# A change to a kernel

A Trainium2 kernel in Tile. Each change is traced through the code before it is run; then its result is given, and at the end why.

## The inputs

From the reference program:

~~~python
kernel_name = 'mk_pixart_seq_d2_seqx_r4_bf32a9'
~~~

The reference program's inputs, by name, type and shape:

~~~text
x: float32 [8, 512, 256]
cond_1024: float32 [8, 256]
ctx_768: float32 [8, 64, 192]
L0_xcond_adaln_w: float32 [2304, 256]
L0_xcond_adaln_b: float32 [2304]
L0_xcond_qn_w: float32 [16]
L0_xcond_qn_b: float32 [16]
L0_xcond_kn_w: float32 [16]
L0_xcond_kn_b: float32 [16]
L0_xcond_ca_in_w: float32 [768, 256]
L0_xcond_ca_in_b: float32 [768]
L0_xcond_ca_out_w: float32 [256, 256]
L0_xcond_ca_out_b: float32 [256]
L0_xcond_cond_w: float32 [256, 192]
L0_xcond_cond_b: float32 [256]
L0_xcond_w1: float32 [1024, 256]
L0_xcond_w3: float32 [1024, 256]
L0_xcond_w2: float32 [256, 1024]
L1_xcond_ln1_w: float32 [256]
L1_xcond_ln1_b: float32 [256]
L1_xcond_g1_w: float32 [256, 256]
L1_xcond_g1_b: float32 [256]
L1_xcond_b1_w: float32 [256, 256]
L1_xcond_b1_b: float32 [256]
L1_xcond_ln2_w: float32 [256]
L1_xcond_ln2_b: float32 [256]
L1_xcond_g2_w: float32 [256, 256]
L1_xcond_g2_b: float32 [256]
L1_xcond_b2_w: float32 [256, 256]
L1_xcond_b2_b: float32 [256]
L1_xcond_sa_wq: float32 [256, 1024]
L1_xcond_sa_wkv: float32 [256, 2048]
L1_xcond_sa_wo: float32 [1024, 256]
L1_xcond_sa_bo: float32 [256]
L1_xcond_ca_lnc_w: float32 [192]
L1_xcond_ca_lnc_b: float32 [192]
L1_xcond_ca_wq: float32 [256, 1024]
L1_xcond_ca_wkv: float32 [192, 2048]
L1_xcond_ca_wo: float32 [1024, 256]
L1_xcond_ca_bo: float32 [256]
L1_xcond_ff_w1: float32 [256, 1024]
L1_xcond_ff_b1: float32 [1024]
L1_xcond_ff_w2: float32 [1024, 256]
L1_xcond_ff_b2: float32 [256]
~~~

## The kernel

This version passes the check below. Parts that the changes do not touch are left out, as marked.

~~~python
from contextlib import ExitStack
import numpy as np
import concourse.bass as bass
import concourse.tile as tile
from concourse import mybir
from concourse.masks import make_identity
from concourse._compat import with_exitstack
F32 = mybir.dt.float32
I32 = mybir.dt.int32
AF = mybir.ActivationFunctionType
ALU = mybir.AluOpType
AX = mybir.AxisListType
ENG = mybir.EngineType
B, N, D, H, T, CD, FF = 8, 512, 256, 16, 64, 192, 1024
P = 128
NT = N // P
EPS0, EPS1 = 1e-6, 1e-5
HD0, HD1 = D // H, 64
DX = D + HD0
NPAIR = H // 2
# ... lines 21 to 29 left out
SH_SA, SC_SA, G_SA, SH_CA, SC_CA, G_CA, SH_FF, SC_FF, G_FF = (i * D for i in range(9))
# ... lines 31 to 34 left out
        self.before, self.after = [], []
def run_blocks(blocks, beside=None):
    beside = dict(beside or {})
    for fn in beside.pop(-1, []):
# ... lines 39 to 41 left out
        for lead, fn in bl.before:
            early.setdefault(max(i - lead, 0), []).append(fn)
        for lag, fn in bl.after:
# ... lines 45 to 47 left out
        for fn in early.get(i, []):
# ... lines 49 to 55 left out
        for fn in (*late.get(i, []), *beside.get(i, [])):
            fn()
        i += 1
def fast_path(ctx: ExitStack, tc: tile.TileContext, a: dict, out: bass.AP):
    nc = tc.nc
    const = ctx.enter_context(tc.tile_pool(name="const", bufs=1))
    xpool = ctx.enter_context(tc.tile_pool(name="xpool", bufs=1))
    small = ctx.enter_context(tc.tile_pool(name="small", bufs=4))
    dram = ctx.enter_context(tc.tile_pool(name="dram", bufs=2, space=bass.MemoryType.DRAM))
    psum = ctx.enter_context(tc.tile_pool(name="psum", bufs=2, space=bass.MemoryType.PSUM))
    turns, extra = [0], []
    def bank_s():
        return psum.tile([P, 2, 512], F32, tag="S", name="ps_S", bufs=2)
    def bank_o():
        return psum.tile([P, 512], F32, tag="O", name="ps_O", bufs=1)
    def bank_d():
        return psum.tile([P, 512], F32, tag="D", name="ps_D", bufs=1)
    def bank_x():
        turns[0] += 1
        n = turns[0] % (2 + len(extra))
        if n < len(extra):
            return extra[n]()
        return psum.tile([P, 512], F32, tag="X", name="ps_X", bufs=2)
    extra.append(bank_d)
    def mm(o, lhsT, rhs, start=True, stop=True):
        nc.tensor.matmul(o, lhsT, rhs, start=start, stop=stop)
    ident = const.tile([P, P], F32, name="ident")
# ... lines 83 to 91 left out
    chk = const.tile([P, 2, 128], F32, name="chk")
# ... lines 93 to 97 left out
    def col(name):
        lo, hi = _COLS[name]
        return cols[:, lo:hi]
    def row(name):
        lo, hi = _ROWS[name]
        return rows[:, lo:hi]
# ... lines 104 to 109 left out
    xs = [xpool.tile([P, NT, D], F32, name=f"x{b}") for b in range(B)]
# ... lines 111 to 122 left out
    ctxzT = const.tile([96, 2, B * T], F32, name="ctxzT")
# ... lines 124 to 127 left out
    def rstd_of(var, n, eps):
        r = small.tile([P, 64], F32, tag="rstd", name="rstd")
        nc.vector.tensor_scalar_add(r[:, :n], var, eps)
        nc.gpsimd.tensor_tensor(r[:, :n], r[:, :n], mhalf[:, :n], ALU.pow)
        return r
    def layernorm(dst, src, eps, parts=NT, width=D):
        st = small.tile([P, NT, 6], F32, tag="st", name="st")
        mv = small.tile([P, NT, 2], F32, tag="mv", name="mv")
        for t in range(parts):
            nc.vector.bn_stats(st[:, t, :], src[:, t, :])
            nc.vector.bn_aggr(mv[:, t, :], st[:, t, :])
        r = rstd_of(mv[:, :parts, 1], parts, eps)
# ... lines 140 to 145 stand in the diff
    w_q0 = keep0.tile([P, 2, D], F32, name="w_q0")
    w_o0 = keep0.tile([P, 2, D], F32, name="w_o0")
    kb0 = keep0.tile([P, 2, B, 2, T], F32, name="kb0")
    vb0 = keep0.tile([P, B, NPAIR, 2, HD0], F32, name="vb0")
    qk_cols = keep0.tile([P, 2], F32, name="qk_cols")
    modd = dram.tile([B, 9 * D], F32, name="modd")
    sa0 = l0.enter_context(ExitStack())
    wk = sa0.enter_context(tc.tile_pool(name="sa0", bufs=2, side="right"))
    hs = [wk.tile([P, NT, H, 32], F32, name=f"h{i}", bufs=1) for i in range(2)]
    sp_stack = ExitStack()
    sp = sp_stack.enter_context(tc.tile_pool(name="setup", bufs=1))
    cT = sp.tile([P, 2, B], F32, name="cT")
    adaw = sp.tile([P, 2, 9 * D], F32, name="adaw")
    scT = sp.tile([P, 2, B], F32, name="scT")
    sc32 = sp.tile([P, 2, 32], F32, name="sc32")
    c32 = sp.tile([P, 2, 32], F32, name="c32")
    sc0 = sp.tile([P, 2, P], F32, name="sc0")
    mod = sp.tile([P, 768], F32, name="mod")
    gb = sp.tile([P, D], F32, name="gb")
    ctxT = sp.tile([96, 2, B * T], F32, name="ctxT")
    condw = sp.tile([96, 2, D], F32, name="condw")
    wk0 = sp.tile([P, 2, D], F32, name="wk0")
# ... lines 168 to 173 stand in the diff
        load_k(ctxT, a["ctxT"], 96)
        load_k(condw, a["cond_wT"], 96)
        for j in range(4):
            nc.sync.dma_start(gb[32 * j : 32 * j + B, :], a["gb_b"][:, D * j : D * j + D].to_broadcast([B, D]))
        nc.sync.dma_start(ctx_in, a["ctx"].rearrange("(t p) d -> p t d", p=P))
# ... lines 179 to 183 left out
        load_k(w_q0, a["wqT"])
        load_k(w_o0, a["woT"])
# ... lines 186 to 194 stand in the diff
    nc.sync.dma_start(cT, a["cT"].rearrange("(k p) b -> p k b", p=P))
    for k in range(2):
        nc.scalar.dma_start(adaw[:, k, 0 : 2 * D], a["adaln_wT"][k * P : (k + 1) * P, 0 : 2 * D])
    for t in range(NT):
        nc.sync.dma_start(xs[0][:, t, :], a["x"][0][t * P : (t + 1) * P, :])
    nc.vector.memset(mod, 0.0)
    nc.vector.memset(gb, 0.0)
    nc.gpsimd.memset(hs[0][:, :, :, HD0 + 1 : 32], 0.0)
    nc.gpsimd.memset(hs[0][:, :, :, HD0 : HD0 + 1], 1.0)
    nc.gpsimd.memset(sc32, 0.0)
    nc.gpsimd.memset(c32, 0.0)
# ... lines 206 to 211 left out
    nc.scalar.activation(scT, cT, AF.Tanh, scale=0.5)
# ... lines 213 to 222 left out
        ps = bank_x()
# ... lines 224 to 230 left out
    def modulation_end():
        ps = bank_x()
# ... lines 233 to 238 left out
    def modulation_columns():
        ps = bank_x()
        for c in range(4):
            nc.tensor.transpose(ps[:, c * P : (c + 1) * P], mod[:, c * P : (c + 1) * P], ident)
# ... lines 243 to 247 left out
    kvT = sp.tile([P, 2, B * T], F32, name="kvT")
    def context0(m):
        ps = bank_x()
        for kc in range(2):
            mm(ps, condw[:, kc, m * P : (m + 1) * P], ctxT[:, kc, :], kc == 0, kc == 1)
        nc.vector.tensor_scalar_add(kvT[:, m, :], ps, col("condb")[:, m : m + 1])
    def keys0(m):
# ... lines 255 to 263 stand in the diff
            mm(ps[:, :D], kvT[:, kc, t * P : (t + 1) * P], wv0[:, kc, :], kc == 0, kc == 1)
        pv = ps[:, :D].rearrange("p (h e d) -> p h e d", e=2, d=HD0)
        bv = row("bv").rearrange("p (h e d) -> p h e d", e=2, d=HD0)
        for i in range(2):
            r = slice(T * i, T * i + T)
# ... lines 269 to 275 stand in the diff
            for j in range(4):
                mm(ps[32 * j : 32 * j + 32, :D], c32[:, k, :], gbw[:, k, D * j : D * j + D], k == 0, k == 1)
        nc.vector.tensor_tensor(gb, ps[:, :D], gb, ALU.add)
    def modulation1_columns():
        ps = bank_x()
        for k in range(2):
            nc.tensor.transpose(ps[:, k * P : (k + 1) * P], gb[:, k * P : (k + 1) * P], ident)
        nc.vector.tensor_copy(gbT.rearrange("p (j k) b -> p k j b", j=4),
                              ps[:, :D].rearrange("p (k j r) -> p k j r", k=2, j=4)[:, :, :, 0:B])
    def modulation1_end():
        for (am, bm, lo, w, wb) in ((a1, b1, 0, "ln1w", "ln1b"), (a2, b2, 4, "ln2w", "ln2b")):
            for k in range(2):
                nc.vector.tensor_scalar(am[:, k, :], gbT[:, lo + k, :], 1.0, col(w)[:, k : k + 1],
                                        ALU.add, ALU.mult)
                nc.vector.tensor_scalar(bm[:, k, :], gbT[:, lo + k, :], 1.0, col(wb)[:, k : k + 1],
# ... lines 291 to 303 stand in the diff
        hT = pool.tile([P, 2, N], F32, tag="hT", name="hT", bufs=bufs)
        for k in range(2):
            ps = bank_x()
            for t in range(NT):
# ... lines 308 to 313 stand in the diff
        return z
    def add_row(b, r):
        nc.gpsimd.tensor_tensor(xs[b], xs[b], r[:, None, :].to_broadcast([P, NT, D]), ALU.add)
    def project_tile(ps, j, lhsT, w, nk, t):
        for k in range(nk):
            mm(ps[:, j * D : (j + 1) * D], lhsT(k)[:, t * P : (t + 1) * P], w[:, k, :], k == 0, k == nk - 1)
    def project_out(qp, lhsT, w, nk, take):
        ps = bank_x()
        for j in range(2):
            project_tile(ps, j, lhsT, w, nk, 2 * qp + j)
        take(qp, ps.rearrange("p (j d) -> p j d", j=2))
    def add_to(b):
        def take(qp, ps):
            x = xs[b][:, 2 * qp : 2 * qp + 2, :]
            nc.vector.tensor_tensor(x, ps, x, ALU.add)
        return take
    def add_gated(pool, b, gate):
        def take(qp, ps):
            tmp = pool.tile([P, 2, D], F32, tag="tmp", name="tmp", bufs=1)
            nc.vector.tensor_tensor(tmp, ps, gate[:, None, :].to_broadcast([P, 2, D]), ALU.mult)
            x = xs[b][:, 2 * qp : 2 * qp + 2, :]
            nc.vector.tensor_tensor(x, x, tmp, ALU.add)
        return take
# ... lines 337 to 341 left out
    def at(i, fn):
        beside.setdefault(max(i, -1), []).append(fn)
    CYCLE = H + 2
    X0, X1 = 9, 13
    def batch1(b):
        s = {}
        base = CYCLE * b
# ... lines 349 to 362 stand in the diff
                                        shift[:, None].to_broadcast([P, NT, H, HD0]), ALU.add)
        def first_modulated(c, par=None):
            lv = parts(s["ln"], c, par)
            n = lv.shape[2]
            hv = s["hv"][:, :, 8 * c : 8 * c + 8] if par is None else s["hv"][:, :, 8 * c + par : 8 * c + 8 : 2]
# ... lines 368 to 370 left out
            nc.vector.tensor_tensor(hv, lv, sh, ALU.add)
# ... lines 372 to 374 left out
        def head_centre(c, par=None):
            hv = s["hv"][:, :, 8 * c : 8 * c + 8] if par is None else s["hv"][:, :, 8 * c + par : 8 * c + 8 : 2]
            sh = [P, NT, hv.shape[2]]
            mean = small.tile(sh, F32, tag=f"mean{sh[2]}", name="mean", bufs=2)
            nc.vector.tensor_reduce(mean, hv, AX.X, ALU.add)
# ... lines 380 to 429 left out
        def group_back(g):
# ... lines 431 to 444 left out
            if g == 3:
                at_, x = s["attn"], xs[b]
                gate = s["bc"][:, None, 2 * D : 3 * D].to_broadcast([P, NT, D])
                nc.gpsimd.tensor_tensor(at_, at_, gate, ALU.mult)
                nc.gpsimd.tensor_tensor(x, x, at_, ALU.add)
        n = 0
        for g in range(4):
            for kt in range(NT):
                while n in (X0, X1):
                    n += 1
                i = base + n
                blocks[i] = block(g, kt)
                if g == 0 and kt == 0:
# ... lines 458 to 464 stand in the diff
                            head_var(0, 0)
                            head_scale(0, 0, nc.vector)
# ... lines 467 to 472 stand in the diff
                        at(1, lambda: head_scale(0, 1))
                        at(2, lambda: first_modulated(1))
# ... lines 475 to 483 stand in the diff
                            at(i - 5, lambda c=c: head_var(c))
# ... lines 485 to 490 left out
                n += 1
# ... lines 492 to 501 stand in the diff
        def turn():
            s["hT"] = transposed(wk2, s["z"], b, modT[:, 2:4, :], modT[:, 0:2, :])
        def queries(c):
            ps = bank_x()
            for k in range(2):
                mm(ps, w_q0[:, k, c * P : (c + 1) * P], s["hT"][:, k, :], k == 0, k == 1)
            s[c] = q = wk2.tile([P, N], F32, tag="q0", name="q0", bufs=2)
            nc.vector.tensor_scalar_add(q, ps, col("bq")[:, c : c + 1])
        def block(c):
            def score():
                pss = [bank_s() for _ in range(2)]
                for j in range(4):
                    r = slice(32 * j, 32 * j + 32)
                    mm(pss[j // 2][:, j % 2, :], kb0[r, c, b, :, :].rearrange("p e t -> p (e t)"), s[c][r, :])
                for u in range(2):
                    s["p", c, u] = p = wk.tile([P, 2, N], F32, tag="p", name="p", bufs=4)
                    nc.scalar.activation(p, pss[u], AF.Exp, scale=HD0 ** -0.5)
            def value():
# ... lines 520 to 528 left out
                den = wk2.tile([P, N], F32, tag="den", name="den", bufs=1)
# ... lines 530 to 533 left out
                s["rec", c] = rec = wk2.tile([P, 8 * N // P], F32, tag="rec", name="rec", bufs=2)
                nc.sync.dma_start(rec, flat(dd))
            return Block([score], [value])
        def inverse(c):
            rec = s["rec", c]
            nc.vector.reciprocal(rec, rec)
            s["rb", c] = rb = wk2.tile([P, N], F32, tag="rb", name="rb", bufs=1)
            rd = dram.tile([4, 2, N], F32, tag="rec0", name="rec0")
            nc.sync.dma_start(flat(rd), rec)
            check(rec)
# ... lines 544 to 553 stand in the diff
            at(base + n + 5, lambda c=c: scaled(c))
        for qp in range(2):
            at(base + CYCLE + 1 + qp, lambda qp=qp: project_out(qp, lambda k: s["oT", k], w_o0, 2,
# ... lines 557 to 567 stand in the diff
            if f == 0:
                s["hid"] = wk3.tile([P, 8, N], F32, tag="hid", name="hid", bufs=1)
            fs = slice(f * P, (f + 1) * P)
            pss = []
            for w in (w_1, w_3):
# ... lines 573 to 575 left out
                pss.append(ps)
            t = wk3.tile([P, N], F32, tag="t", name="t")
            nc.scalar.activation(t, pss[0], AF.Tanh, scale=0.5)
            nc.vector.scalar_tensor_tensor(t, t, 1.0, pss[0], ALU.add, ALU.mult)
            nc.vector.tensor_tensor(s["hid"][:, f, :], pss[1], t, ALU.mult)
        def down(t):
            qp, j = divmod(t, 2)
            if j == 0:
                s["ps"] = bank_x()
# ... lines 585 to 592 stand in the diff
            at(base + 16 + t, lambda t=t: down(t))
# ... lines 594 to 620 stand in the diff
        t1 = wk.tile([P, N], F32, tag="t1", name="t1")
        t2 = wk.tile([P, N], F32, tag="t2", name="t2")
# ... lines 623 to 627 left out
        nc.gpsimd.tensor_tensor(dst, t1, t2, ALU.add)
    kv1_stack = ExitStack()
    kv1 = {}
    def open_keys1():
        kv1["pool"] = pool = kv1_stack.enter_context(tc.tile_pool(name="kv1", bufs=2))
        kv1["w"] = w = pool.tile([96, 2, H * HD1], F32, name="w_ck", bufs=1)
        load_k(w, a["ca_wk2"], 96)
        for n in ("rope_c", "rope_s2"):
            kv1[n] = t = pool.tile([P, T], F32, name=f"t_{n}", bufs=1)
            nc.sync.dma_start(t, a[n][:, 0:T])
    def keys1(p):
# ... lines 639 to 645 stand in the diff
        nc.sync.dma_start(k_d[:, p], kv1[p].rearrange("p (b t) -> p b t", b=B))
    wk2 = wk3 = w_1 = w_3 = w_2 = None
    wpool = nk = rope_c = rope_s = w_sq = w_sk = w_sv = w_so = ready = None
    def open_cross():
        nonlocal wk2
        sp_stack.close()
        wk2 = l0.enter_context(tc.tile_pool(name="ca0", bufs=2))
        open_keys1()
    def open_ff():
        nonlocal wk3, w_1, w_3, w_2
        kv1_stack.close()
        wk3 = l0.enter_context(tc.tile_pool(name="ff0", bufs=2))
        w_1, w_3, w_2 = (wk3.tile([P, k, n // k], F32, tag=name, name=name, bufs=1)
# ... lines 659 to 661 left out
    def open_block1():
        nonlocal wpool, nk, rope_c, rope_s, w_sq, w_sk, w_sv, w_so
        sa0.close()
        wpool = ctx.enter_context(tc.tile_pool(name="wpool", bufs=5, side="right"))
        nk = ctx.enter_context(tc.tile_pool(name="nk", bufs=1, side="right"))
# ... lines 667 to 671 left out
    def first_norm():
        nonlocal ready
        ready = normed(nk, 0, EPS1)
        add_row(0, row("sabo"))
    def first_turn():
        nonlocal ready
# ... lines 678 to 692 stand in the diff
    extra.clear()
    cross = {}
    kvs = []
    def kv_first():
        w = wpool.tile([P, 2, NPAIR, 2, T], F32, tag="w4", name="kv", bufs=1)
        kvs.append((w[:, 0], w[:, 1]))
# ... lines 699 to 708 left out
        cross.update(v=load_w("ca_wvp", 1, 96), o=load_w("ca_wo", 2), q=load_w("ca_wq2", 0),
                     s=load_table("rope_s2", "s"))
    def cross_values(wk, p):
        ps = bank_x()
# ... lines 713 to 717 left out
    with tc.tile_pool(name="ph4", bufs=2) as wk:
        NG = H // 4
        kb, vb = kv_first()
        first_rows = []
# ... lines 722 to 724 left out
        def batch4(b):
            s = {}
            base = 2 * NG * b
            def rows_():
                s["z"] = normed(nk, b, EPS1)
                add_row(b, row("sabo"))
            def turn():
# ... lines 732 to 753 left out
            def queries(g, pss=None):
                turned(g, w_sq, "q", pss)
# ... lines 756 to 850 left out
        for b, (score, value, sums, inverse, scaled, out_tiles, _) in enumerate(todo):
            base = 2 * NG * b
# ... lines 853 to 862 left out
        def slots():
            n = B * NG * NT
            for i in range(-2, n + 1):
# ... lines 866 to 871 left out
                if i % 2:
                    for fn in steps.get(i // 2, []):
                        fn()
# ... lines 875 to 878 left out
            first_rows.append(normed(nk, 0, EPS1))
            add_row(0, row("cabo"))
            for p in range(NPAIR):
                cross_values(wk, p)
                if p % 2:
                    (sums_back, inverse, inverse_back, lambda g: None)[p // 2](NG - 1)
# ... lines 885 to 890 stand in the diff
            slots()
    w_co, w_cq, rope_s2, ready = cross["o"], cross["q"], cross["s"], first_rows[1]
    extra.extend([bank_d, bank_o])
    with tc.tile_pool(name="ph5", bufs=2) as wk:
# ... lines 895 to 906 stand in the diff
                turned_rows[i] = transposed((nk, wk)[i % 2], turned_rows[i], i % B, am, bm, 1)
        ss = [{} for _ in range(B)]
        def outer(b, pp):
            s = ss[b]
            if pp == 0:
                s["vw"] = wk.tile([P, NPAIR, D], F32, tag="vw", name="vw")
            ps = bank_x()
            for i in range(2):
                p = 2 * pp + i
                mm(ps[:, i * D : (i + 1) * D], kvs[b % 2][1][:, p, :, :].rearrange("p e k -> p (e k)"), w_co[:, p, :])
            nc.scalar.copy(s["vw"][:, 2 * pp : 2 * pp + 2, :], ps.rearrange("p (i d) -> p i d", i=2))
        def queries(n):
            b, p = divmod(n, NPAIR)
            if b == B:
                return
            ps = bank_x()
            for k in range(2):
                mm(ps, w_cq[:, k, p * P : (p + 1) * P], turned_rows[b][:, k, :], k == 0, k == 1)
            ss[b][p] = q = wk.tile([P, N], F32, tag="q", name="q", bufs=7)
            rope_pair(wk, ps[:, None, :], rope_c[:, None, :], rope_s2[:, None, :], [P, 1, N], q[:, None, :])
        def score(b, pp):
# ... lines 928 to 932 left out
            s["p", pp] = pr = wk.tile([P, 2, N], F32, tag="p", name="p", bufs=8)
# ... lines 934 to 964 left out
        def out_tile(b, t, lhsT, w):
            s = ss[b]
# ... lines 967 to 973 stand in the diff
        def up(b, ff):
# ... lines 975 to 977 left out
            ps = bank_s()
            for i in range(2):
                f = 2 * ff + i
                for k in range(2):
                    mm(ps[:, i, :], w_f1[:, k, f * P : (f + 1) * P], turned_rows[B + b][:, k, :], k == 0, k == 1)
            for i in range(2):
                f = 2 * ff + i
# ... lines 985 to 997 stand in the diff
            two = small.tile([1, 2], F32, name="two")
            for i, op in enumerate((ALU.max, ALU.min)):
                nc.vector.tensor_reduce(two[:, i : i + 1], ps[0:1, i * P : (i + 1) * P], AX.X, op)
            low = small.tile([1, 1], F32, name="low")
            nc.vector.tensor_scalar(low, two[:, 1:2], 1.0 / BOUND, 1.0, ALU.is_gt, ALU.mult)
            good = const.tile([1, 1], I32, name="good")
            nc.vector.tensor_scalar(good, two[:, 0:1], BOUND, low, ALU.is_lt, ALU.mult)
            return good
        def cross():
# ... lines 1007 to 1026 stand in the diff
                        if j == 1:
                            inverse(b - 1, 1)
# ... lines 1029 to 1033 left out
                        load_kb(b + 1)
                        load_vb(b + 1)
# ... lines 1036 to 1049 stand in the diff
                    if b == 0 and ff < 3:
                        (lambda: scaled(B - 1, 0), lambda: inverse(B - 1, 1), lambda: scaled(B - 1, 1))[ff]()
# ... lines 1052 to 1054 left out
                turn(B + b + 1)
                for t in range(4):
                    down(b, t)
# ... lines 1058 to 1064 stand in the diff
            return feed_forward()
# ... lines 1066 to 1068 left out
        self.before, self.after = [], []
def pipeline(items):
    early, late = {}, {}
    for i, it in enumerate(items):
        for lead, fn in it.before:
            early.setdefault(max(i - lead, 0), []).append(fn)
        for lag, fn in it.after:
            late.setdefault(i + 2 + lag, []).append(fn)
    n = len(items)
    i = 0
    while i < n + 2 or any(k >= i for k in late):
        for fn in early.get(i, []):
# ... lines 1081 to 1088 left out
        for fn in late.get(i, []):
            fn()
        i += 1
def general_path(ctx: ExitStack, tc: tile.TileContext, a: dict, out: bass.AP):
    nc = tc.nc
    const = ctx.enter_context(tc.tile_pool(name="const", bufs=1))
    xpool = ctx.enter_context(tc.tile_pool(name="xpool", bufs=1))
    wpool = ctx.enter_context(tc.tile_pool(name="wpool", bufs=7))
    small = ctx.enter_context(tc.tile_pool(name="small", bufs=4))
    psum = ctx.enter_context(tc.tile_pool(name="psum", bufs=2, space=bass.MemoryType.PSUM))
    def bank(tag, bufs):
        return psum.tile([P, 512], F32, tag=tag, name=f"ps_{tag}", bufs=bufs)
    def bank_s():
        return bank("S", 3)
    def bank_t():
        return bank("T", 1)
    def bank_o():
        return bank("O", 2)
    def bank_x():
        return bank("X", 2)
    def mm(o, lhsT, rhs, start=True, stop=True):
        nc.tensor.matmul(o, lhsT, rhs, start=start, stop=stop)
    ident = const.tile([P, P], F32, name="ident")
# ... lines 1112 to 1122 left out
    def col(name):
        lo, hi = _COLS[name]
        return cols[:, lo:hi]
    def row(name):
        lo, hi = _ROWS[name]
        return rows[:, lo:hi]
    xs = [xpool.tile([P, NT, D], F32, name=f"x{b}") for b in range(B)]
# ... lines 1130 to 1137 left out
    ctxzT = const.tile([96, 2, B * T], F32, name="ctxzT")
# ... lines 1139 to 1142 left out
    def rstd_of(var, n, eps):
        r = small.tile([P, 64], F32, tag="rstd", name="rstd")
        nc.vector.tensor_scalar_add(r[:, :n], var, eps)
        nc.gpsimd.tensor_tensor(r[:, :n], r[:, :n], mhalf[:, :n], ALU.pow)
        return r
    def layernorm(dst, src, eps, parts=NT, width=D):
        st = small.tile([P, NT, 6], F32, tag="st", name="st")
        mv = small.tile([P, NT, 2], F32, tag="mv", name="mv")
        for t in range(parts):
            nc.vector.bn_stats(st[:, t, :], src[:, t, :])
            nc.vector.bn_aggr(mv[:, t, :], st[:, t, :])
        r = rstd_of(mv[:, :parts, 1], parts, eps)
        for t in range(parts):
            nc.vector.tensor_scalar(dst[:, t, :width], src[:, t, :], mv[:, t, 0:1], r[:, t : t + 1],
                                    ALU.subtract, ALU.mult)
    l0 = ctx.enter_context(ExitStack())
    keep0 = l0.enter_context(tc.tile_pool(name="keep0", bufs=1))
# ... lines 1160 to 1165 left out
    with tc.tile_pool(name="setup", bufs=1) as sp:
        cT = sp.tile([P, 2, B], F32, name="cT")
# ... lines 1168 to 1174 left out
        ctx_in = sp.tile([P, 4, CD], F32, name="ctx_in")
# ... lines 1176 to 1221 left out
            nc.vector.tensor_scalar_add(kT0[:, m, :], ps, col("bk")[:, m : m + 1])
        gb = sp.tile([B, 4 * D], F32, name="gb")
        linear_rows(gb, cT, gbw, gbb, 4 * D)
        gbT = sp.tile([P, 8, B], F32, name="gbT")
# ... lines 1226 to 1233 left out
        ctx_z = sp.tile([P, 4, CD], F32, name="ctx_z")
# ... lines 1235 to 1239 left out
            nc.vector.tensor_scalar(ctxzT[:, k, :], ps[:96, :], col("lncw")[:96, k : k + 1],
                                    col("lncb")[:96, k : k + 1], ALU.mult, ALU.add)
# ... lines 1242 to 1247 left out
    def spread(dst, b, lo, n):
        ps = bank_x()
        mm(ps[:, :n], selb[:, b, :], mod[:, lo : lo + n])
        nc.scalar.copy(dst, ps[:, :n])
    def softmax_rows(ps, p, den):
        nm = small.tile([P, 1], F32, tag="nm", name="nm")
        nc.vector.tensor_reduce(nm, ps, AX.X, ALU.max, negate=True)
        nc.scalar.activation(p, ps, AF.Exp, bias=nm, accum_out=den)
    def softmax_groups(ps, p):
        pv, sv = (t.rearrange("p (g k) -> p g k", g=8) for t in (p, ps))
# ... lines 1258 to 1266 left out
        ps = bank_t()
# ... lines 1268 to 1291 left out
    with tc.tile_pool(name="ph1", bufs=2) as wk:
# ... lines 1293 to 1295 left out
            def norm():
                bc = wk.tile([P, 3 * D], F32, tag="bc", name="bc")
                spread(bc[:, 0 : 2 * D], b, SH_SA, 2 * D)
                spread(bc[:, 2 * D : 3 * D], b, G_SA, D)
                h = wk.tile([P, NT, DX], F32, tag="h", name="h")
                nc.gpsimd.memset(h[:, :, D:DX], 0.0)
                layernorm(h, xs[b], EPS0)
                hx = h[:, :, 0:D]
                nc.gpsimd.tensor_tensor(hx, hx, bc[:, None, D : 2 * D].to_broadcast([P, NT, D]), ALU.mult)
                nc.gpsimd.tensor_tensor(hx, hx, bc[:, None, 0:D].to_broadcast([P, NT, D]), ALU.add)
                z = wk.tile([P, NT, DX], F32, tag="zx", name="zx")
                nc.gpsimd.memset(z[:, :, D:DX], 0.0)
                hv = hx.rearrange("p t (h d) -> p t h d", d=HD0)
                zv = z[:, :, 0:D].rearrange("p t (h d) -> p t h d", d=HD0)
                mean = small.tile([P, NT, H], F32, tag="mean", name="mean", bufs=2)
                nc.vector.tensor_reduce(mean, hv, AX.X, ALU.add)
                nc.vector.tensor_scalar_mul(mean, mean, 1.0 / HD0)
                nc.vector.tensor_tensor(zv, hv, mean[:, :, :, None].to_broadcast([P, NT, H, HD0]), ALU.subtract)
                sq = wk.tile([P, NT, D], F32, tag="tok", name="sq")
                nc.scalar.activation(sq, z[:, :, 0:D], AF.Square)
                var = small.tile([P, NT, H], F32, tag="var", name="var", bufs=2)
                nc.vector.tensor_reduce(var, sq.rearrange("p t (h d) -> p t h d", d=HD0), AX.X, ALU.add)
                nc.vector.tensor_scalar_mul(var, var, 1.0 / HD0)
                r = rstd_of(var.rearrange("p t h -> p (t h)"), NT * H, EPS0)
                rv = r.rearrange("p (t h) -> p t h", t=NT)
                nc.vector.tensor_tensor(zv, zv, rv[:, :, :, None].to_broadcast([P, NT, H, HD0]), ALU.mult)
                s.update(bc=bc, h=h, z=z)
# ... lines 1323 to 1401 left out
    with tc.tile_pool(name="ph2", bufs=2) as wk:
# ... lines 1403 to 1405 left out
            def prepare():
                gate = wk.tile([P, D], F32, tag="gate", name="gate", bufs=3)
                spread(gate, b, G_CA, D)
                hT = normed_T(wk, xs[b], b, EPS0, modT[:, 2:4, :], modT[:, 0:2, :])
                tsl = slice(b * T, (b + 1) * T)
                for c in range(2):
                    ps = bank_x()
                    for k in range(2):
                        mm(ps, w_q0[:, k, c * P : (c + 1) * P], hT[:, k, :], k == 0, k == 1)
                    q = wk.tile([P, N], F32, tag="q", name="q", bufs=4)
                    nc.vector.tensor_scalar(q, ps, col("bq")[:, c : c + 1], HD0 ** -0.5, ALU.add, ALU.mult)
                    kb = wk.tile([P, 8, T], F32, tag="kb", name="kb", bufs=4)
                    nc.gpsimd.tensor_tensor(kb, kT0[:, None, c, tsl].to_broadcast([P, 8, T]),
                                            col("mask")[:, :, None].to_broadcast([P, 8, T]), ALU.mult)
                    s[c] = (q, kb)
                ps = bank_x()
                for half in range(2):
                    o = ps[half * T : (half + 1) * T, 0:D]
                    for k in range(2):
                        mm(o, kvT[:, k, tsl], wv0[:, k, :], k == 0, False)
                    mm(o, ones[:, :T], row("bv"), False, True)
                vb = wk.tile([P, 8, 2, HD0], F32, tag="vb", name="vb", bufs=3)
                nc.gpsimd.memset(vb, 0.0)
                pv = ps[:, 0:D].rearrange("p (h e d) -> p h e d", e=2, d=HD0)
                for half in range(2):
                    r = slice(half * T, (half + 1) * T)
                    nc.scalar.copy(vb[r, :, half, :], pv[r, :, half, :])
                s.update(gate=gate, vb=vb)
# ... lines 1434 to 1463 left out
                nc.vector.tensor_tensor(tmp, ps, s["gate"][:, None, :].to_broadcast([P, 2, D]), ALU.mult)
# ... lines 1465 to 1477 left out
    with tc.tile_pool(name="ph3", bufs=2) as wk:
        def prepare3(b):
            gate = wk.tile([P, D], F32, tag="gate", name="gate")
            spread(gate, b, G_FF, D)
            return gate, normed_T(wk, xs[b], b, EPS0, modT[:, 6:8, :], modT[:, 4:6, :])
        ready = prepare3(0)
# ... lines 1484 to 1520 left out
        ps = bank_x()
# ... lines 1522 to 1528 left out
        def take(qp, ps):
            x = xs[b][:, 2 * qp : 2 * qp + 2, :]
            nc.vector.tensor_tensor(x, ps, x, ALU.add)
        return take
    with tc.tile_pool(name="ph4", bufs=2) as wk:
# ... lines 1534 to 1536 left out
            def norm():
                s["hT"] = normed_T(wk, xs[b], b, EPS1, a1, b1)
# ... lines 1539 to 1600 left out
    w_f2 = load_w("ff_w2")
    with tc.tile_pool(name="ph5", bufs=2) as wk:
# ... lines 1603 to 1605 left out
            def norm():
                s["hT"] = normed_T(wk, xs[b], b, EPS1, a1, b1)
# ... lines 1608 to 1656 left out
            def queries(p):
                s[p] = rope_tokens(wk, w_cq, s["hT"], p, "q")
# ... lines 1659 to 1668 left out
    with tc.tile_pool(name="ph6", bufs=2) as wk:
        ready = normed_T(wk, xs[0], 0, EPS1, a2, b2)
# ... lines 1671 to 1686 left out
        good = fast_path(fast, tc, a, out)
# ... lines 1688 to 1761 left out
~~~

## The check

Each version is built for the chip and then run in the instruction-level simulator with its race detector on. The run must end, and the outputs must be finite and agree with the reference within bounds. A version can fail by a data race, a semaphore race, a deadlock, NaN or inf, wrong values, a read of memory that it has not written, or a refusal by the build. The simulator fills memory that was never written with NaN and refuses most reads of bytes that still belong to an earlier tile. Tile gives a tile its slot at its first write; tiles of one tag take their slots in the order in which the code first writes them, while other ready work may be reordered; a deadlock over slots is found when the kernel is built.

## Change 1, to the kernel above

~~~diff
--- before.py
+++ after.py
@@ -140,6 +140,24 @@
         for t in range(parts):
             nc.vector.tensor_scalar(dst[:, t, :width], src[:, t, :], mv[:, t, 0:1], r[:, t : t + 1],
                                     ALU.subtract, ALU.mult)
+    def norm_pieces(dst, x, eps, width=D):
+        s = {}
+        def stats(t0):
+            if t0 == 0:
+                s["st"] = small.tile([P, NT, 6], F32, tag="st", name="st")
+                s["mv"] = small.tile([P, NT, 2], F32, tag="mv", name="mv")
+            for t in range(t0, t0 + 2):
+                nc.vector.bn_stats(s["st"][:, t, :], x[:, t, :])
+            for t in range(t0, t0 + 2):
+                nc.vector.bn_aggr(s["mv"][:, t, :], s["st"][:, t, :])
+            if t0:
+                s["r"] = rstd_of(s["mv"][:, :, 1], NT, eps)
+        def apply():
+            d = dst()
+            for t in range(NT):
+                nc.vector.tensor_scalar(d[:, t, :width], x[:, t, :], s["mv"][:, t, 0:1], s["r"][:, t : t + 1],
+                                        ALU.subtract, ALU.mult)
+        return [lambda: stats(0), lambda: stats(2), apply]
     l0 = ctx.enter_context(ExitStack())
     keep0 = l0.enter_context(tc.tile_pool(name="keep0", bufs=1))
     modT = keep0.tile([P, 8, B], F32, name="modT")
@@ -168,6 +186,7 @@
     wv0 = sp.tile([P, 2, D], F32, name="wv0")
     gbw = sp.tile([P, 2, 4 * D], F32, name="gbw")
     ctx_in = sp.tile([P, 4, CD], F32, name="ctx_in")
+    bk_even = sp.tile([P, 2], F32, name="bk_even")
     def load_k(dst, src, p=P):
         nc.sync.dma_start(dst, src.rearrange("(k p) f -> p k f", p=p))
     def load_rest():
@@ -186,9 +205,9 @@
         for b in range(2, B):
             load_x(b)
     def awake(n):
-        ps = bank_s()
+        ps = bank_o()
         for _ in range(n):
-            mm(ps[:, 0, 0:256], ident, chk.rearrange("p i c -> p (i c)"))
+            mm(ps[:, 0:256], ident, chk.rearrange("p i c -> p (i c)"))
     first_mod = bank_x()
     ms = ExitStack()
     ms.enter_context(tc.manual_schedule(engines={ENG.PE, ENG.DVE, ENG.Activation, ENG.Pool}))
@@ -255,9 +274,10 @@
         ps = bank_x()
         for kc in range(2):
             mm(ps, wk0[:, kc, m * P : (m + 1) * P], kvT[:, kc, :], kc == 0, kc == 1)
-        for e in range(2):
-            nc.vector.tensor_scalar(kb0[:, m, :, e, :], ps.rearrange("p (b t) -> p b t", b=B),
-                                    col("bk")[:, m : m + 1], col("parity")[:, e : e + 1], ALU.add, ALU.mult)
+        pv = ps.rearrange("p (b t) -> p b t", b=B)
+        nc.scalar.activation(kb0[:, m, :, 0, :], pv, AF.Identity, bias=bk_even[:, m : m + 1], scale=col("parity")[:, 0:1])
+        nc.vector.tensor_scalar(kb0[:, m, :, 1, :], pv, col("bk")[:, m : m + 1], col("parity")[:, 1:2],
+                                ALU.add, ALU.mult)
     def values0(t):
         ps = bank_x()
         for kc in range(2):
@@ -269,7 +289,7 @@
             for e in range(2):
                 nc.vector.tensor_tensor(vb0[T * e : T * e + T, 2 * t + i, :, e, :], pv[r, :, e, :], bv[r, :, e, :],
                                         ALU.add)
-    gbT = sp.tile([P, 8, B], F32, name="gbT")
+    gbT = keep0.tile([P, 8, B], F32, name="gbT")
     def modulation1():
         ps = bank_x()
         for k in range(2):
@@ -291,13 +311,12 @@
                                         ALU.add, ALU.mult)
                 nc.vector.tensor_tensor(bm[:, k, :], bm[:, k, :], gbT[:, lo + 2 + k, :], ALU.add)
     ctx_z = sp.tile([P, 4, CD], F32, name="ctx_z")
-    def context1():
-        for k in range(2):
-            ps = bank_x()
-            for t in range(4):
-                nc.tensor.transpose(ps[:96, t * P : (t + 1) * P], ctx_z[:, t, k * 96 : (k + 1) * 96], ident)
-            nc.vector.tensor_scalar(ctxzT[:, k, :], ps[:96, :], col("lncw")[:96, k : k + 1],
-                                    col("lncb")[:96, k : k + 1], ALU.mult, ALU.add)
+    def context1(k):
+        ps = bank_x()
+        for t in range(4):
+            nc.tensor.transpose(ps[:96, t * P : (t + 1) * P], ctx_z[:, t, k * 96 : (k + 1) * 96], ident)
+        nc.vector.tensor_scalar(ctxzT[:, k, :], ps[:96, :], col("lncw")[:96, k : k + 1],
+                                col("lncb")[:96, k : k + 1], ALU.mult, ALU.add)
     def spread(dst, b, lo, n):
         nc.sync.dma_start(dst, modd[b : b + 1, lo : lo + n].to_broadcast([P, n]))
     def transposed(pool, z, b, am, bm, bufs=2):
@@ -308,6 +327,12 @@
                 nc.tensor.transpose(ps[:, t * P : (t + 1) * P], z[:, t, k * P : (k + 1) * P], ident)
             nc.scalar.activation(hT[:, k, :], ps, AF.Identity, bias=bm[:, k, b : b + 1], scale=am[:, k, b : b + 1])
         return hT
+    def normed_in_pieces(pool, b, eps, take):
+        def rows_():
+            z = pool.tile([P, NT, D], F32, tag="z", name="z", bufs=1)
+            take(z)
+            return z
+        return norm_pieces(rows_, xs[b], eps)
     def normed(pool, b, eps):
         z = pool.tile([P, NT, D], F32, tag="z", name="z", bufs=1)
         layernorm(z, xs[b], eps)
@@ -349,14 +374,18 @@
         def parts(v, c, par):
             hd = slice(8 * c, 8 * c + 8) if par is None else slice(8 * c + par, 8 * c + 8, 2)
             return v.rearrange("p t (h d) -> p t h d", d=HD0)[:, :, hd]
-        def norm():
-            s["bc"] = bc = wk.tile([P, 3 * D], F32, tag="bc", name="bc")
-            s["h"] = hs[b % 2]
-            s["hv"] = s["h"][:, :, :, 0:HD0]
-            s["ln"] = ln = wk.tile([P, NT, D], F32, tag="ln", name="ln", bufs=1)
-            layernorm(ln, xs[b], EPS0)
-            if b:
-                spread(bc, b, SH_SA, 3 * D)
+        def norm(n):
+            if n == 0:
+                s["bc"] = bc = wk.tile([P, 3 * D], F32, tag="bc", name="bc")
+                s["h"] = hs[b % 2]
+                s["hv"] = s["h"][:, :, :, 0:HD0]
+                s["ln"] = wk.tile([P, NT, D], F32, tag="ln", name="ln", bufs=1)
+                s["pieces"] = norm_pieces(lambda: s["ln"], xs[b], EPS0)
+                if b:
+                    spread(bc, b, SH_SA, 3 * D)
+            s["pieces"][n]()
+            if b and n == 2:
+                ln, bc = s["ln"], s["bc"]
                 nc.gpsimd.tensor_tensor(ln, ln, bc[:, None, D : 2 * D].to_broadcast([P, NT, D]), ALU.mult)
                 shift = bc[:, 0:D].rearrange("p (h d) -> p h d", d=HD0)
                 nc.gpsimd.tensor_tensor(s["hv"], ln.rearrange("p t (h d) -> p t h d", d=HD0),
@@ -458,7 +487,8 @@
                     if b == 0:
                         def before():
                             head_rows()
-                            norm()
+                            for n in range(3):
+                                norm(n)
                             nc.vector.tensor_copy(qk_cols, cols[:, 0:2])
                             first_modulated(0, 0)
                             head_centre(0, 0)
@@ -467,6 +497,7 @@
                         def gate():
                             spread(s["bc"][:, 2 * D : 3 * D], b, G_SA, D)
                         at(-1, before)
+                        at(0, lambda: awake(3))
                         at(0, lambda: first_modulated(0, 1))
                         at(0, lambda: head_centre(0, 1))
                         at(1, lambda: head_var(0, 1))
@@ -475,9 +506,10 @@
                         at(3, lambda: head_centre(1))
                         at(4, lambda: head_var(1))
                         at(4, lambda: head_scale(1))
-                        at(6, gate)
+                        at(5, gate)
                     else:
-                        at(i - 10, norm)
+                        for m in range(3):
+                            at(i - 11 + m, lambda m=m: norm(m))
                         at(i - 6, head_rows)
                         for c in range(2):
                             at(i - 6, lambda c=c: head_centre(c))
@@ -492,10 +524,15 @@
     def batch2(b):
         s = {}
         base = CYCLE * (b + 1)
-        def prepare():
-            s["gate"] = gate = wk2.tile([P, D], F32, tag="gate", name="gate", bufs=3)
-            spread(gate, b, G_CA, D)
-            s["z"] = normed(wk2, b, EPS0)
+        def prepare(n):
+            if n == 0:
+                s["gate"] = gate = wk2.tile([P, D], F32, tag="gate", name="gate", bufs=3)
+                spread(gate, b, G_CA, D)
+                s["pieces"] = normed_in_pieces(wk2, b, EPS0, lambda z: s.update(z=z))
+            s["pieces"][n]()
+            if n < 2:
+                return
+            gate = s["gate"]
             gb = wk2.tile([P, D], F32, tag="gb", name="gb", bufs=1)
             nc.gpsimd.tensor_tensor(gb, gate, row("cab0"), ALU.mult)
             add_row(b, gb)
@@ -544,10 +581,11 @@
             nc.sync.dma_start(rb, rd.rearrange("j e n -> (j e) n")[:, None, :].to_broadcast([8, HD0, N]))
         def scaled(c):
             nc.vector.tensor_tensor(s["oT", c], s["oT", c], s["rb", c], ALU.mult)
-        at(base + 3, prepare)
-        at(base + 5, turn)
-        at(base + 6, lambda: queries(0))
-        at(base + 7, lambda: queries(1))
+        for n in range(3):
+            at(base + 3 + n, lambda n=n: prepare(n))
+        at(base + 6, turn)
+        at(base + 7, lambda: queries(0))
+        at(base + 8, lambda: queries(1))
         for c, n in enumerate((X0, X1)):
             blocks[base + n] = block(c)
             at(base + n + 3, lambda c=c: inverse(c))
@@ -557,11 +595,13 @@
                                                             add_gated(wk2, b, s["gate"])))
     def batch3(b):
         s = {}
-        base = CYCLE * (b + 2) + (3 if b in (B - 3, B - 2) else 0)
-        def prepare():
-            s["gate"] = gate = wk3.tile([P, D], F32, tag="gate3", name="gate3")
-            spread(gate, b, G_FF, D)
-            s["z"] = normed(wk2, b, EPS0)
+        base = CYCLE * (b + 2) + (3 if b in (B - 3, B - 2) else -2 if b == B - 1 else 0)
+        def prepare(n):
+            if n == 0:
+                s["gate"] = gate = wk3.tile([P, D], F32, tag="gate3", name="gate3")
+                spread(gate, b, G_FF, D)
+                s["pieces"] = normed_in_pieces(wk2, b, EPS0, lambda z: s.update(z=z))
+            s["pieces"][n]()
         def turn():
             s["hT"] = transposed(wk2, s["z"], b, modT[:, 6:8, :], modT[:, 4:6, :])
         def up(f):
@@ -585,8 +625,9 @@
             project_tile(s["ps"], j, lambda k: s["hid"][:, k, :], w_2, 8, t)
             if j == 1:
                 add_gated(wk2, b, s["gate"])(qp, s["ps"].rearrange("p (j d) -> p j d", j=2))
-        at(base + 5, prepare)
-        at(base + 7, turn)
+        for n, i in enumerate((5, 5, 5) if b == B - 1 else (4, 5, 7)):
+            at(base + i, lambda n=n: prepare(n))
+        later.append((base + 7, turn))
         for f in range(8):
             at(base + 8 + f, lambda f=f: up(f))
         for t in range(4):
@@ -594,27 +635,31 @@
     blocks = [Block([], []) for _ in range(CYCLE * (B + 2))]
     for b in range(B):
         batch1(b)
+    ctx_pieces = norm_pieces(lambda: ctx_z, ctx_in, EPS1, CD)
     at(-1, load_rest)
+    at(-1, lambda: awake(3))
     at(0, lambda: nc.vector.tensor_copy(sc32[:, :, 0:B], scT))
     at(1, modulation)
     at(3, modulation_columns)
-    at(3, modulation_end)
+    at(4, modulation_end)
     at(4, lambda: context0(0))
     at(5, lambda: context0(1))
-    at(6, lambda: nc.gpsimd.memset(vb0, 0.0))
+    at(5, lambda: nc.vector.tensor_scalar(bk_even, col("bk"), col("parity")[:, 0:1], 1.0, ALU.mult, ALU.mult))
+    at(6, lambda: nc.gpsimd.memset(hs[1][:, :, :, HD0 + 1 : 32], 0.0))
+    at(6, lambda: nc.gpsimd.memset(hs[1][:, :, :, HD0 : HD0 + 1], 1.0))
     at(7, lambda: keys0(0))
-    at(8, lambda: keys0(1))
-    for h in hs[1:]:
-        at(5, lambda h=h: nc.gpsimd.memset(h[:, :, :, HD0 + 1 : 32], 0.0))
-        at(5, lambda h=h: nc.gpsimd.memset(h[:, :, :, HD0 : HD0 + 1], 1.0))
-    for t, i in enumerate((9, 9, 11, 12)):
+    at(8, lambda: nc.gpsimd.memset(vb0, 0.0))
+    at(9, lambda: keys0(1))
+    for t, i in enumerate((10, 11, 14, 15)):
         at(i, lambda t=t: values0(t))
-    at(9, lambda: layernorm(ctx_z, ctx_in, EPS1, 4, CD))
-    at(12, lambda: nc.vector.tensor_copy(c32[:, :, 0:B], cT))
-    at(13, modulation1)
-    at(13, context1)
-    at(14, modulation1_columns)
-    at(15, modulation1_end)
+    for n, i in enumerate((10, 11, 13)):
+        at(i, ctx_pieces[n])
+    at(13, lambda: nc.vector.tensor_copy(c32[:, :, 0:B], cT))
+    at(15, modulation1)
+    at(16, modulation1_columns)
+    at(16, lambda: context1(0))
+    at(17, lambda: context1(1))
+    at(3 * CYCLE, modulation1_end)
     k_d = dram.tile([P, NPAIR, B, T], F32, name="k_d", bufs=1)
     v_d = dram.tile([P, NPAIR, B, T], F32, name="v_d", bufs=1)
     def rope_pair(wk, ps, c, sn, shape, dst):
@@ -639,7 +684,7 @@
         ps = bank_x()
         for k in range(2):
             mm(ps, kv1["w"][:, k, p * P : (p + 1) * P], ctxzT[:, k, :], k == 0, k == 1)
-        kv1[p] = q = kv1["pool"].tile([P, N], F32, tag="q", name="q", bufs=3)
+        kv1[p] = q = kv1["pool"].tile([P, N], F32, tag="q", name="q", bufs=5)
         rope_pair(kv1["pool"], ps.rearrange("p (j n) -> p j n", j=B), kv1["rope_c"][:, None, :], kv1["rope_s2"][:, None, :],
                   [P, B, T], q.rearrange("p (j n) -> p j n", j=B))
     def store_keys1(p):
@@ -678,15 +723,18 @@
         ready = transposed(nk, ready, 0, a1, b1, 1)
     at(CYCLE, open_cross)
     for p in range(NPAIR):
-        at(CYCLE + 2 + 2 * p, lambda p=p: keys1(p))
-        at(CYCLE + 5 + 2 * p, lambda p=p: store_keys1(p))
-    at(2 * CYCLE + 2, open_ff)
+        at(CYCLE + 4 + p, lambda p=p: keys1(p))
+        at(CYCLE + 8 + p, lambda p=p: store_keys1(p))
+    at(2 * CYCLE, open_ff)
     at(CYCLE * B + X1 + 3, open_block1)
-    at(CYCLE * (B + 1) + 10, first_norm)
-    at(CYCLE * (B + 1) + 12, first_turn)
+    at(CYCLE * (B + 1) + 1, first_norm)
+    at(CYCLE * (B + 1) + 3, first_turn)
+    later = []
     for b in range(B):
         batch2(b)
         batch3(b)
+    for i, fn in later:
+        at(i, fn)
     run_blocks(blocks, beside)
     ms.close()
     l0.close()
@@ -885,6 +933,8 @@
             scaled(NG - 1, [nc.gpsimd, nc.vector])
             load_vb(0)
             first_rows.append(transposed(nk, first_rows[0], 0, a1, b1, 1))
+            first_rows.append(normed(nk, 1, EPS1))
+            add_row(1, row("cabo"))
             for qp in range(2):
                 out_tiles(qp)
         with tc.manual_schedule(engines={ENG.PE, ENG.DVE, ENG.Activation, ENG.Pool}):
@@ -895,12 +945,17 @@
         w_f1 = load_w("ff_w1", 1)
         w_f2 = load_w("ff_w2", 3)
         kvs.append(tuple(wk.tile([P, NPAIR, 2, T], F32, name=n, bufs=1) for n in ("kb", "vb")))
-        turned_rows = {0: ready}
-        def rows_(i):
+        turned_rows = {0: ready, 1: first_rows[2]}
+        pieces = {}
+        def rows_(i, n=None):
             if i < 2 * B:
                 b = i % B
-                turned_rows[i] = normed(nk, b, EPS1)
-                add_row(b, row("ffb2" if i // B else "cabo"))
+                if not n:
+                    pieces[i] = normed_in_pieces(nk, b, EPS1, lambda z: turned_rows.update({i: z}))
+                for piece in pieces[i] if n is None else pieces[i][n : n + 1]:
+                    piece()
+                if n in (None, 2):
+                    add_row(b, row("ffb2" if i // B else "cabo"))
         def turn(i):
             if i < 2 * B:
                 am, bm = ((a1, b1), (a2, b2))[i // B]
@@ -967,7 +1022,10 @@
             if t % 2 == 0:
                 s["ps"] = bank_x()
             project_tile(s["ps"], t % 2, lhsT, w, 8, t)
-            if t % 2:
+            if b == B - 1 and w is w_f2 and t > 1:
+                x = xs[b][:, t, :]
+                nc.vector.tensor_tensor(x, s["ps"][:, (t % 2) * D : (t % 2 + 1) * D], x, ALU.add)
+            elif t % 2:
                 add_to(b)(t // 2, s["ps"].rearrange("p (j d) -> p j d", j=2))
         def cross_out(b, t):
             out_tile(b, t, lambda k: ss[b]["p", k // 2][:, k % 2, :], ss[b]["vw"])
@@ -985,13 +1043,17 @@
                 nc.scalar.activation(s["hid"][:, f, :], ps[:, i, :], AF.Gelu, bias=col("ffb1")[:, f : f + 1])
         def down(b, t):
             out_tile(b, t, lambda k: ss[b]["hid"][:, k, :], w_f2)
-            if t % 2:
+            if b == B - 1 and t > 1:
+                nc.sync.dma_start(out[b][P * t : P * t + P], xs[b][:, t, :])
+            elif t % 2:
                 lo = P * (t - 1)
                 nc.sync.dma_start(out[b][lo : lo + 2 * P].rearrange("(t p) d -> p t d", p=P), xs[b][:, t - 1 : t + 1, :])
-        def within():
+        def extremes():
             top = small.tile([P, 2], F32, name="top")
             for i, op in enumerate((ALU.max, ALU.min)):
                 nc.vector.tensor_reduce(top[:, i : i + 1], chk[:, i, :], AX.X, op)
+            return top
+        def within(top):
             ps = bank_x()
             for i in range(2):
                 nc.tensor.transpose(ps[0:1, i * P : (i + 1) * P], top[:, i : i + 1], ident)
@@ -1007,20 +1069,22 @@
             LEAD = 3
             for n in range(LEAD):
                 queries(n)
+                if n:
+                    outer(0, n - 1)
             for z in kvs[1]:
                 nc.gpsimd.memset(z, 0.0)
             for b in range(B):
                 for j in range(NPAIR):
                     if j % 2 == 0:
+                        queries(NPAIR * b + j + LEAD)
                         score(b, j // 2)
                     if b and j in (5, 6):
                         cross_out(b - 1, j - 4)
-                    queries(NPAIR * b + j + LEAD)
-                    if (b, j) == (0, 1):
-                        rows_(1)
+                    if j % 2:
+                        queries(NPAIR * b + j + LEAD)
                     if j < 2:
-                        outer(b, 2 * j)
-                        outer(b, 2 * j + 1)
+                        for pp in (2 * j, 2 * j + 1) if b else (2 + j,):
+                            outer(b, pp)
                     if b:
                         if j == 0:
                             scaled(b - 1, 0)
@@ -1036,14 +1100,14 @@
                     if j == 4:
                         sums(b, 0)
                         turn(b + 1)
-                    if j == 5:
-                        rows_(b + 2)
+                    if j > 4:
+                        rows_(b + 2, j - 5)
                     if j == 6:
                         inverse(b, 0)
                     if j == 7:
                         sums(b, 1)
         def feed_forward():
-            good = None
+            good = top = None
             for b in range(B):
                 for ff in range(4):
                     up(b, ff)
@@ -1058,7 +1122,9 @@
                     if t == 1:
                         rows_(B + b + 2)
                 if b == 1:
-                    good = within()
+                    top = extremes()
+                if b == 2:
+                    good = within(top)
             return good
         with tc.manual_schedule(engines={ENG.PE, ENG.DVE, ENG.Activation, ENG.Pool}):
             cross()
~~~

### Trace

1. Hunks, in order.
   - `norm_pieces`: a layernorm cut into two stats steps and an apply (small tags `st`, `mv`, `rstd`).
   - `bk_even` in `sp`; `awake` moves from tag S to tag O.
   - `keys0`: half to ScalarE, half to VectorE.
   - `gbT` moves to `keep0`; `context1(k)` is split.
   - `normed_in_pieces` (tag `z`).
   - `batch1` norm in three steps; `awake(3)` at -1 and 0; `gate` at 5.
   - `batch2` and `batch3` prepare in pieces, later turns, shifted bases, the `later` list.
   - Setup steps moved; `kv1` `q` bufs 3 to 5; `keys1`, `open_ff`, `first_norm`, `first_turn` moved.
   - ph4 tail: row 1 is normed early. ph5: `rows_`, `queries`, `outer` reordered; the last batch's tiles 2 and 3 are stored per tile; `extremes` is split from `within`.

2. `awake` on O. `ps = bank_o()` has bufs=1 and 512 columns, and `ps[:, 0:256]` fits one bank. Could it be claimed while an accumulation in O is open, stalling PE on its own later matmuls? The printed new calls are at -1 and 0, during block 0, before a first value group can close over it. The tile has no reader, so its last matmul releases it. The `run_blocks` body is left out, but a value needs the exp of its score first. No cycle is shown.

3. `keys0`. For e=0 the result is `pv*parity0 + bk_even`, with bk_even = bk·parity0·1.0, which equals (pv+bk)·parity0. `bk_even` is written at 5 and read at 7 and 9. ScalarE may read PSUM and take [P,1] bias and scale pointers. Both engines read one bank, a collision by the Trainium skill's PSUM page if simultaneous, but it is one tile and the accesses go through Tile's same-bank ordering. Closed.

4. `gbT` lifetime. `modulation1_end` now runs at 3·18=54, after `sp_stack.close()` at 18. It reads `gbT`, now in `keep0`, and `col(...)`. `gb` is last read at 16 and `ctx_z` at 17, before the close. `keep0` grows after `sp` opens; `good = const.tile(...)` likewise adds to an outer pool after inner ones have opened. The first printed use of `a1` is `first_turn` at 165. Closed.

5. Setup order. `modulation_end` is at 4 and the G_SA spread of `gate` at 5; batch 1's spread comes at 18-11=7. The memset of `vb0` is at 8, its first `values0` at 10, its batch2 use at about 27. `hs[1]` columns 16:32 are set at 6, its `hv` at 9, `head_centre` at 12. `c32` is filled at 13 and used at 15. `ctx_pieces` run at 10, 11, 13. Every source precedes its reader.

6. Rotating small tiles. Can a held `rstd` (bufs 4) be needed again before its `apply`? The widest gap for ctx is r at 11 to apply at 13. At 13, `head_var(0)` and `head_var(1)` of batch 1 come first, if one rstd each: three live, four slots. In steady state batch2 has r at offset 4 and apply at 5, batch3 at 5 and 7, batch1 at 8 and 9; `head_var` comes at 13. At most two of these live. `st` and `mv` overlap at most three deep (offset 7). In ph5 the pieces at j=5,6,7 belong to one row. Closed.

7. `z` in `wk2` (bufs 1). Batch2 writes it at base+5 and `turn` reads at base+6. Batch3(b-1) writes at the same base's +7, and its turn is also at +7. Would turn run before apply? `later.append((base + 7, turn))` is registered after all prepares, so it follows. Shifted b=5: base 129, apply 136, turn 136; batch2(6) apply 131, turn 132. Last b=7: base 160, prepare all at 165, turn 167. `xs[7]` is finished by batch2(7) project_out at 144+19=163 and 164. Closed.

8. `hid` (bufs 1). Batch3(6): base 147, down at 163..166. Batch3(7): up(0) at 168. Disjoint. `hT` (bufs 2): batch3(6) is read through 162, and batch3(7) is written at 167.

9. Held X banks. `down(0)` keeps `s["ps"]` until `down(1)`. The rotation D,X,X comes round on the third following call. At 163: down(0), then one `project_out`; at 164: down(1). One call lies between. At 165 `first_turn` is registered before `down(2)`, so no call separates down(2) and down(3) there. No blocking.

10. `kv1`. `keys1(p)` at 22+p, `store_keys1(p)` at 26+p. `keys1(5)` at 27 needs slot 0, whose store was at 26. The last store is at 33 and `open_ff` at 36; batch3(0) first needs `wk3` at 40. Growth is 4 KiB in a pool that closes before the larger `ff0` opens: w_ck 8192, tables 512, q 10240, t1/t2 8192, about 27 KiB, against weights 24576 plus hid 16384 and more. `w_ck` reads `ctxzT` from 16 and 17. Closed.

11. `first_norm` at 163 follows `open_block1` at 160; `xs[0]` finished batch3 long before. Its turn is at 165.

12. ph4 tail. The list becomes [z0, hT0, z1], so `ready=first_rows[1]` and `turned_rows[1]=first_rows[2]` match. z1 takes the single `z` slot after the transposes of z0. Only batch 7's tail is pending in the printed part, so `xs[1]` is complete. The norm reads before `add_row(1, ...)`.

13. ph5 rows. `turn(1)` at b=0, j=4 reads z1; `rows_(2, 2)` writes `z` at j=7, after it. The None case runs all three pieces, because `not n` covers None and 0. At b=6, i=8 norms `xs[0]`, whose cross outputs ended during b=1. Closed.

14. Queries. 0..2 up front; j=0 issues 3 then score 0 (q0,q1); j=1 issues 4; j=2 issues 5 then score on q2,q3. Under seven live. At j=5 n=8b+8 needs `turn(b+1)`, done at j=4. `outer(0, ·)`: 0 and 1 in the lead, then `(2 + j,)` gives 2 and 3, all four once. `cross_out` pairs that stay open see no more bank_x calls than before, since even-j queries moved ahead of them.

15. Last batch stores. t=2 reads `ps[:, 0:256]`, then t=3 writes columns 256..511 of the same bank; Tile orders the bank, and half 0 has already been consumed. DMA source and destination are both [128,256]. The test `w is w_f2` keeps cross_out out. One PSUM input, legal.

16. `extremes` at b=1 writes `top`; `within(top)` at b=2 reads it. `good` is returned after the loop. Last check writes come at b=0.

17. Weighing: no printed line breaks an order, a shape or a slot count. The riskiest access is `batch3`'s single-slot `z` between apply and turn, closed by `for i, fn in later:` registering turns last. Second is `gbT` read at 54, closed by its move to `keep0`. Residual risk lies in the left-out scheduling lines. The forecast is a pass.

Verdict before the run: it passes the check (chance of passing: 80 in 100).

### Result

The version passed the check. It also gave the right result on a Trainium2 chip.

## Why change 1 passed

A near version deadlocked:

~~~text
DeadlockException: Deadlock detected!
Tile gate_2705 (needed by I-2706, InstDMACopy from kernel.py::321) is waiting for a slot of tag 'gate' (without tag= or offset=, a tile's tag is its name) of pool 'ca0' (bufs=3); all of that tag's slots are held by gate_1407, gate_2062, gate_820.
Tile bc_1539 (needed by I-1541, InstDMACopy from kernel.py::321) is waiting for a slot of tag 'bc' (without tag= or offset=, a tile's tag is its name) of pool 'sa0' (bufs=2); all of that tag's slots are held by bc_475, bc_967.
[cut]
~~~

From that version to this one:

~~~diff
--- before.py
+++ after.py
@@ -509,6 +509,6 @@
                         at(5, gate)
                     else:
-                        for n in range(3):
-                            at(i - 11 + n, lambda n=n: norm(n))
+                        for m in range(3):
+                            at(i - 11 + m, lambda m=m: norm(m))
                         at(i - 6, head_rows)
                         for c in range(2):
~~~

The likeliest place to break was the reuse of a loop name in `batch1`. There `n` counts blocks: `i = base + n`, `blocks[i] = block(g, kt)`, `n += 1`. This version schedules the norm pieces with `for m in range(3):`, so the counter is untouched. For b=0, `for n in range(3):` stands inside `def before()`, where `n` is local.

The near version wrote `for n in range(3):` in the body itself. On the first block of each b > 0 it left n=2, so the next block went to base+3. Skipping 9 and 13, the sixteen blocks then took 0, 3 to 8, 10 to 12 and 14 to 19. `CYCLE` is 18, so the fifteenth, `block(3, 2)`, fell on the next batch's base and was overwritten by `blocks[i] = block(g, kt)` for b=1 to 6. The sixteenth went to base+19 in place of base+17, two places late and inside the next batch's span.

The message shows `bc_1539` waiting while `bc_475` and `bc_967` hold both slots of 'bc', and `gate_2705` behind three gates. `group_back` reads `s["bc"]` at `g == 3`, so the misplaced group 3 likely kept `bc` unreleased. The report is cut and the full cycle is unseen. The rule comes from the code (a Python loop variable outlives its loop) and the message.

The trace in hindsight. No single step decided it: steps 6, 7 and 10 close real slot risks, but none tests `m` against the block counter `n`, the point that separates this version from the deadlock. Step 6 overcounts at "at most three deep (offset 7)": at offset 7 only batch3's and batch1's `mv` overlap, which is two, as batch2 applied at 5 and batch3's `st` was last read at 5; four slots suffice either way. Step 13 names the wrong test: `not n` only builds the pieces, and `pieces[i] if n is None` is what runs all three. Steps 2 and 14 lean on left-out lines (the `run_blocks` body, the opening and closing `cross_out` calls). The build settles that no slot deadlock arises; the simulator run settles the value and read doubts there, and the separate chip run gave the right result.

To carry over. When a change adds a loop inside a loop body that keeps a hand-advanced counter, check that the new loop variable does not reuse the counter's name, and recount the positions the counter then gives.
